# A change to a kernel

A Trainium2 kernel in Tile for eight cores. Each change is traced through the code before it is run; then its result is given, and at the end why.

## The inputs

From the reference program:

~~~python
kernel_name = 'mk_sandwich_d1_jaxref_r8_2fe901'
~~~

The reference program's inputs, by name, type and shape, before any split over the cores:

~~~text
L0_attn_x: bfloat16 [1, 2048, 128]
L0_attn_Wq: bfloat16 [128, 128]
L0_attn_Wk: bfloat16 [128, 128]
L0_attn_Wv: bfloat16 [128, 128]
L0_attn_gq: bfloat16 [8]
L0_attn_gk: bfloat16 [8]
L0_attn_Wo: bfloat16 [128, 128]
L0_attn_bo: bfloat16 [128]
L0_attn_ln_w: bfloat16 [128]
L0_attn_ln_b: bfloat16 [128]
L0_ffn_ln_gamma: bfloat16 [128]
L0_ffn_ln_beta: bfloat16 [128]
L0_ffn_router_w: bfloat16 [128, 8]
L0_ffn_gate_up_w: bfloat16 [8, 128, 1024]
L0_ffn_down_w: bfloat16 [8, 512, 128]
L0_ffn_shared_gate_up_w: bfloat16 [128, 256]
L0_ffn_shared_down_w: bfloat16 [128, 128]
~~~

## The kernel

This version passes the check below.

~~~python
import math
import numpy as np
import concourse.bass as bass
import concourse.tile as tile
from concourse import mybir
F32 = mybir.dt.float32
BF16 = mybir.dt.bfloat16
F16 = mybir.dt.float16
ACT = mybir.ActivationFunctionType
ALU = mybir.AluOpType
AX = mybir.AxisListType
NCORES = 8
D = 128
H = 16
HD = 8
TOK = 256
NT = TOK // 128
THRESH = 0.29514
SHARP = 15.0
EPS = 1e-5
E = 8
F = 512
FC = F // 128
SIG10 = 1.0 / (1.0 + math.exp(-10.0))
SIGM10 = 1.0 / (1.0 + math.exp(10.0))
ALL = [list(range(NCORES))]
GROUPS = [(0, 0, 64), (0, 64, 64), (1, 0, 64), (1, 64, 32), (1, 96, 32)]
SLOTS = 4
def input_shard_spec():
    return {"L0_attn_x": (None, ("core_a", "core_b", "hbm"), None)}
def kernel(tc, ins, outs):
    nc = tc.nc
    out = outs[0]
    pid = nc.vector.partition_id()
    NG = len(GROUPS)
    eye = np.eye(128, dtype=np.float16)
    hm = np.zeros((128, H, 32), np.float16)
    for p in range(128):
        hm[p, p // HD, :] = 1.0
    rep = np.zeros((128, 128), np.float16)
    for p in range(128):
        rep[p % HD, p] = 1.0
    iot = np.tile(np.arange(E, dtype=np.float16), (128, 1))
    eye_d = nc.inline_tensor(eye, name="eye_table")
    c16_d = nc.inline_tensor(np.concatenate([rep, hm.reshape(128, -1), iot], axis=1), name="c16_table")
    with (
        tc.sbuf_pool(name="const", bufs=1) as cst,
        tc.sbuf_pool(name="work", bufs=2) as wk,
        tc.sbuf_pool(name="sig", bufs=4) as sgp,
        tc.psum_pool(name="ps_s", bufs=3) as ps_s,
        tc.psum_pool(name="ps_m", bufs=1) as ps_m,
        tc.sbuf_pool(name="gath", bufs=1) as gp,
        tc.manual_schedule(engines={mybir.EngineType.PE, mybir.EngineType.Activation, mybir.EngineType.DVE, mybir.EngineType.Pool}),
    ):
        x_sb = cst.tile([128, NT, D], BF16, name="x_sb")
        nc.sync.dma_start(out=x_sb[:], in_=ins["L0_attn_x"][0].rearrange("(n p) d -> p n d", p=128))
        ident = cst.tile([128, 128], F16, name="ident")
        nc.scalar.dma_start(out=ident[:], in_=eye_d[:])
        wall = cst.tile([128, 3, D], BF16, name="wall")
        nc.sync.dma_start(out=wall[:, 1, :], in_=ins["L0_attn_Wk"][:, :])
        nc.scalar.dma_start(out=wall[:, 0, :], in_=ins["L0_attn_Wq"][:, :])
        lnwb = cst.tile([128, 2], BF16, name="lnwb")
        nc.sync.dma_start(out=lnwb[:, 0:1], in_=ins["L0_attn_ln_w"][:].rearrange("(p o) -> p o", o=1))
        nc.sync.dma_start(out=lnwb[:, 1:2], in_=ins["L0_attn_ln_b"][:].rearrange("(p o) -> p o", o=1))
        consts = cst.tile([128, 128 + H * 32 + E], F16, name="consts")
        nc.sync.dma_start(out=consts[:], in_=c16_d[:])
        nc.sync.dma_start(out=wall[:, 2, :], in_=ins["L0_attn_Wv"][:, :])
        rep_t = consts[0:HD, 0:128]
        hmask = consts[:, 128 : 128 + H * 32].rearrange("p (h q) -> p h q", h=H)
        iota = consts[:, 128 + H * 32 :]
        g8 = cst.tile([HD, 2], BF16, name="g8")
        nc.gpsimd.dma_start(out=g8[:, 0:1], in_=ins["L0_attn_gq"][:].rearrange("(p o) -> p o", o=1))
        nc.gpsimd.dma_start(out=g8[:, 1:2], in_=ins["L0_attn_gk"][:].rearrange("(p o) -> p o", o=1))
        mhalf = cst.tile([128, 1], F32, name="mhalf")
        nc.gpsimd.memset(mhalf[:], -0.5)
        ones = cst.tile([128, 128], F16, name="ones")
        nc.gpsimd.memset(ones[:], 1.0)
        mine = gp.tile([128, 2 * TOK], F16, name="mine")
        every = gp.tile([128, NCORES, 2 * TOK], F16, name="every")
        fin = gp.tile([128, NT, D], BF16, name="fin")
        evs = [gp.tile([m, NCORES, D], BF16, name=f"ev{g}") for g, (n, p0, m) in enumerate(GROUPS)]
        ccm = tc.collective(replica_groups=ALL, shared_outs=[every[:]] + [e[:] for e in evs], sems=1 + NG)
        cc = ccm.__enter__()
        warm = wk.tile([128, 1], F32, name="warm")
        nc.scalar.activation(out=warm[:], in_=ones[:, 0:1], func=ACT.Sqrt)
        st = wk.tile([128, NT, 6], F32, name="st")
        mv = cst.tile([128, NT, 2], F32, name="mv")
        xch = wk.tile([128, NT, D], F16, name="xch")
        for n in range(NT):
            nc.vector.bn_stats(out=st[:, n, :], in_=x_sb[:, n, :])
        for n in range(NT):
            nc.vector.bn_aggr(out=mv[:, n, :], in_=st[:, n, :])
        for n in range(NT):
            nc.vector.tensor_scalar(out=xch[:, n, :], in0=x_sb[:, n, :], scalar1=mv[:, n, 0:1], scalar2=None, op0=ALU.subtract)
        va = wk.tile([128, 2, NT], F32, name="va")
        nc.vector.tensor_scalar(out=va[:, 1, :], in0=mv[:, :, 1], scalar1=1.0 + EPS, scalar2=EPS * EPS, op0=ALU.mult, op1=ALU.add)
        nc.vector.tensor_scalar(out=va[:, 0, :], in0=mv[:, :, 1], scalar1=EPS, scalar2=None, op0=ALU.add)
        sd = wk.tile([128, 2, NT], F32, name="sd")
        nc.scalar.activation(out=sd[:], in_=va[:], func=ACT.Sqrt)
        xT_ps = ps_s.tile([128, NT, 128], F16, name="xT_ps", tag="s")
        xT = wk.tile([128, NT, 128], F16, name="xT")
        xTs = wk.tile([128, NT, 128], F16, name="xTs")
        for n in range(NT):
            nc.tensor.transpose(xT_ps[:, n, :], xch[:, n, :], ident[:])
        for n in range(NT):
            nc.vector.tensor_scalar(out=xTs[:, n, :], in0=xT_ps[:, n, :], scalar1=lnwb[:, 0:1], scalar2=None, op0=ALU.mult)
            if n == 0:
                sdh = wk.tile([128, NT], F16, name="sdh")
                nc.vector.tensor_copy(out=sdh[:], in_=sd[:, 1, :])
        sdT_ps = ps_m.tile([1, NT, 128], F16, name="sdT_ps", tag="m")
        for n in range(NT):
            nc.tensor.transpose(sdT_ps[:, n, :], sdh[:, n : n + 1], ident[:])
        sdT = wk.tile([1, NT, 128], F16, name="sdT")
        nc.vector.tensor_copy(out=sdT[:], in_=sdT_ps[:])
        bq_ps = ps_m.tile([1, 2 * D], F32, name="bq_ps", tag="acc")
        qk_ps = ps_s.tile([128, NT, 512], F32, name="qk_ps", tag="s")
        nc.tensor.matmul(qk_ps[:, 0, 0 : 2 * D], lhsT=xTs[:, 0, :], rhs=wall[:, 0:2, :], start=True, stop=False)
        nc.tensor.matmul(bq_ps[:], lhsT=lnwb[:, 1:2], rhs=wall[:, 0:2, :], start=True, stop=True)
        nc.tensor.matmul(qk_ps[:, 1, 0 : 2 * D], lhsT=xTs[:, 1, :], rhs=wall[:, 0:2, :], start=True, stop=False)
        bq = wk.tile([1, 2 * D], F16, name="bq")
        nc.scalar.copy(out=bq[:], in_=bq_ps[:])
        for n in range(NT):
            nc.tensor.matmul(qk_ps[:, n, 0 : 2 * D], lhsT=sdT[:, n, :], rhs=bq[:], start=False, stop=True)
        rs = cst.tile([128, 2, NT], F32, name="rs")
        nc.vector.reciprocal(out=rs[:], in_=sd[:])
        lim12 = wk.tile([128, NT], F32, name="lim12")
        nc.vector.tensor_scalar(out=lim12[:], in0=rs[:, 1, :], scalar1=1e12, scalar2=None, op0=ALU.mult)
        qT = cst.tile([128, TOK], F16, name="qT")
        sq = wk.tile([128, NT, 2 * H, HD], F32, name="sq")
        ss = wk.tile([128, NT, 2 * H], F32, name="ss")
        nrm = wk.tile([128, NT, 2 * H], F32, name="nrm")
        rn = wk.tile([128, NT, 2 * H], F32, name="rn")
        qkh = wk.tile([128, NT, 2 * H, HD], F16, name="qkh")
        dummy = wk.tile([128, 1], F32, name="dummy")
        qmg = [cst.tile([128, H, m], F16, name=f"qm{g}") for g, (n, p0, m) in enumerate(GROUPS)]
        def make_qm(g, h0, h1):
            n, p0, m = GROUPS[g]
            a = m // 32
            nc.vector.tensor_tensor(
                out=qmg[g][:, h0:h1, :].rearrange("p h (a q) -> p h a q", q=32),
                in0=qT[:, n * 128 + p0 : n * 128 + p0 + m].rearrange("p (o a q) -> p o a q", o=1, q=32).to_broadcast([128, h1 - h0, a, 32]),
                in1=hmask[:, h0:h1, :].unsqueeze(2).to_broadcast([128, h1 - h0, a, 32]),
                op=ALU.mult,
            )
        gk_ps = ps_s.tile([128, NT, D], F32, name="gk_ps", tag="s")
        v_sb = wk.tile([128, NT, D], F32, name="v_sb")
        bd = cst.tile([128, 2, H, HD], F16, name="bd")
        def l2_scale(n):
            nc.vector.scalar_tensor_tensor(
                out=qkh[:, n],
                in0=rn[:, n, :].unsqueeze(2).to_broadcast([128, 2 * H, HD]),
                scalar=lim12[:, n : n + 1],
                in1=qk_ps[:, n, 0 : 2 * D].rearrange("p (h d) -> p h d", d=HD),
                op0=ALU.min,
                op1=ALU.mult,
            )
        def l2_transpose(n):
            qkT_ps = ps_m.tile([128, 2, 128], F16, name="qkT_ps", tag="m")
            for t in (0, 1):
                nc.tensor.transpose(qkT_ps[:, t, :], qkh[:, n, t * H : (t + 1) * H, :].rearrange("p h d -> p (h d)"), ident[:])
            return qkT_ps
        def l2_copy(n, qkT_ps):
            nc.vector.tensor_copy(out=qT[:, n * 128 : (n + 1) * 128], in_=qkT_ps[:, 0, :])
            nc.vector.tensor_copy(out=mine[:, n * 128 : (n + 1) * 128], in_=qkT_ps[:, 1, :])
        for n in range(NT):
            nc.scalar.activation(out=sq[:, n].rearrange("p a b -> p (a b)"), in_=qk_ps[:, n, 0 : 2 * D], func=ACT.Square)
            nc.vector.tensor_reduce(out=ss[:, n, :], in_=sq[:, n], axis=AX.X, op=ALU.add)
        for n in range(NT):
            nc.scalar.activation(out=nrm[:, n, :], in_=ss[:, n, :], func=ACT.Sqrt)
        nc.scalar.activation(out=dummy[:], in_=nrm[:, NT - 1, 0:1], func=ACT.Sigmoid)
        nc.scalar.copy(out=xT[:], in_=xT_ps[:])
        nc.vector.reciprocal(out=rn[:, 0, :], in_=nrm[:, 0, :])
        l2_scale(0)
        gcol_ps = ps_m.tile([128, 2], F32, name="gcol_ps", tag="acc")
        nc.tensor.matmul(gcol_ps[:], lhsT=rep_t, rhs=g8[:], start=True, stop=True)
        gcol = cst.tile([128, 2], F32, name="gcol")
        t0_ps = l2_transpose(0)
        nc.vector.reciprocal(out=rn[:, 1, :], in_=nrm[:, 1, :])
        l2_copy(0, t0_ps)
        make_qm(0, 0, 8)
        make_qm(0, 8, 16)
        l2_scale(1)
        nc.vector.tensor_copy(out=gcol[:], in_=gcol_ps[:])
        for t in (1, 0):
            nc.vector.tensor_scalar(out=bd[:, t], in0=hmask[:, :, 0:HD], scalar1=gcol[:, t : t + 1], scalar2=None, op0=ALU.mult)
        flags = {"started": False}
        accs = {}
        kv = [mine] + [None] * (NCORES - 1)
        def unit_list(g, js):
            m = GROUPS[g][2]
            kts = [(j, n) for j in js for n in range(NT)]
            cols = [(j, n, c) for j, n in kts for c in range(0, H * m, 512)]
            return [(g, cols[i : i + 2]) for i in range(0, len(cols), 2)]
        def emit_s(u):
            g, cols = u
            ps = ps_s.tile([128, 2, 512], F32, name="s_ps", tag="s")
            q = qmg[g][:].rearrange("p h q -> p (h q)")
            for k, (j, n, c) in enumerate(cols):
                nc.tensor.matmul(ps[:, k, :], lhsT=kv[j][:, n * 128 : (n + 1) * 128], rhs=q[:, c : c + 512], start=True, stop=True)
            sg = sgp.tile([128, 2, 512], F16, name="sg")
            nc.scalar.activation(out=sg[:], in_=ps[:], func=ACT.Sigmoid, bias=-SHARP * THRESH, scale=SHARP)
            return sg
        def emit_av(u, sg):
            g, cols = u
            m = GROUPS[g][2]
            w = HD * (128 // m)
            acc = accs["acc"]
            for k, (j, n, c) in enumerate(cols):
                for b in range(4):
                    i = c // 128 + b
                    nc.tensor.matmul(
                        acc[:, g % SLOTS, i * w : (i + 1) * w],
                        lhsT=sg[:, k, b * 128 : (b + 1) * 128],
                        rhs=kv[j][:, TOK + n * 128 + i * w : TOK + n * 128 + (i + 1) * w],
                        start=not flags["started"],
                        stop=True,
                        skip_group_check=True,
                    )
                    flags["started"] = True
        EARLY = 2
        sched = []
        for g in range(EARLY):
            sched += [(u, False) for u in unit_list(g, [0])]
        NEARLY = len(sched)
        for g in range(NG):
            us = unit_list(g, range(0 if g >= EARLY else 1, NCORES))
            sched += [(u, i == len(us) - 1) for i, u in enumerate(us)]
        pend = []
        def push_s(i):
            u, last = sched[i]
            pend.append((u, emit_s(u), last))
        for n in range(NT):
            nc.tensor.matmul(qk_ps[:, n, 2 * D : 3 * D], lhsT=xT[:, n, :], rhs=wall[:, 2, :], start=True, stop=True)
        t1_ps = l2_transpose(1)
        push_s(0)
        l2_copy(1, t1_ps)
        for n in range(NT):
            nc.vector.tensor_scalar(out=v_sb[:, n, :], in0=qk_ps[:, n, 2 * D : 3 * D], scalar1=rs[:, 0, n : n + 1], scalar2=None, op0=ALU.mult)
        for n in range(NT):
            nc.tensor.matmul(gk_ps[:, n, :], lhsT=mine[:, n * 128 : (n + 1) * 128], rhs=bd[:, 1].rearrange("p h d -> p (h d)"), start=True, stop=True)
        nc.vector.tensor_tensor(out=mine[:, TOK:], in0=gk_ps[:].rearrange("p n d -> p (n d)"), in1=v_sb[:].rearrange("p n d -> p (n d)"), op=ALU.mult)
        inc = cc.remote_dma_broadcast_einops(every[:], mine[:], remote_sem=cc.sems[0], repeat="R p f -> S p R f")
        cc.wait_inc(cc.sems[0], inc, acquire=[every[:]])
        accs["acc"] = ps_m.tile([128, SLOTS, D], F32, name="acc", tag="acc")
        make_qm(1, 0, H)
        for i in range(1, NEARLY):
            push_s(i)
            if len(pend) > 2:
                pu, psg, pl = pend.pop(0)
                emit_av(pu, psg)
        last_copy = None
        for j in range(1, NCORES):
            t = cst.tile([128, 2 * TOK], F16, name=f"kv{j}")
            last_copy = nc.vector.tensor_copy(out=t[:], in_=every[:, bass.ds((pid + j) % NCORES, 1), :].rearrange("p o f -> p (o f)"))
            kv[j] = t
        def later(d):
            tc.add_manual_dep(d.ins, last_copy.ins.name, mybir.DependencyInfo(mybir.DependencyClass.Sync, mybir.DependencyReason.DATA), reason="after the gather")
        def load(shape, src, name, dt=BF16):
            t = cst.tile(shape, dt, name=name)
            later(nc.sync.dma_start(out=t[:], in_=src))
            return t
        hpms = sorted({128 // m for _, _, m in GROUPS})
        wor = {}
        for hpm in hpms:
            wt = cst.tile([128 // hpm, hpm, D], BF16, name=f"wor{hpm}")
            for i in range(H // hpm):
                later(
                    nc.sync.dma_start(
                        out=wt[i * HD : (i + 1) * HD, :, :],
                        in_=ins["L0_attn_Wo"][i * hpm * HD : (i + 1) * hpm * HD, :].rearrange("(hh d) o -> d hh o", hh=hpm),
                    )
                )
            wor[hpm] = wt
        bob = load([128, D], ins["L0_attn_bo"][:].partition_broadcast(128), "bob")
        gbb = cst.tile([128, 2], BF16, name="gbb")
        later(nc.sync.dma_start(out=gbb[:, 0:1], in_=ins["L0_ffn_ln_gamma"][:].rearrange("(p o) -> p o", o=1)))
        later(nc.sync.dma_start(out=gbb[:, 1:2], in_=ins["L0_ffn_ln_beta"][:].rearrange("(p o) -> p o", o=1)))
        rw = load([128, E], ins["L0_ffn_router_w"][:, :], "rw")
        sgu = load([128, 256], ins["L0_ffn_shared_gate_up_w"][:, :], "sgu")
        sdn = load([128, D], ins["L0_ffn_shared_down_w"][:, :], "sdn")
        guw = cst.tile([128, E, 2 * F], BF16, name="guw")
        dnw = cst.tile([128, E, FC, D], BF16, name="dnw")
        for e in range(E):
            later(nc.sync.dma_start(out=guw[:, e, :], in_=ins["L0_ffn_gate_up_w"][e]))
            later(nc.sync.dma_start(out=dnw[:, e, :, :], in_=ins["L0_ffn_down_w"][e].rearrange("(c p) d -> p c d", p=128)))
        wog, bdp, gTg = {}, {}, []
        xc = cst.tile([128, NT, D], F32, name="xc")
        boc = cst.tile([128, D], F32, name="boc")
        def setup():
            yield
            for n in range(NT):
                nc.vector.tensor_scalar(out=xc[:, n, :], in0=x_sb[:, n, :], scalar1=mv[:, n, 0:1], scalar2=None, op0=ALU.subtract)
            for hpm in hpms:
                bdp[hpm] = cst.tile([128, hpm, H // hpm, HD], F16, name=f"bdp{hpm}")
                nc.vector.tensor_copy(out=bdp[hpm][:], in_=bd[:, 0].rearrange("p (i hh) d -> p hh i d", hh=hpm))
            yield
            for g, (n, p0, m) in enumerate(GROUPS):
                yield
                hpm = 128 // m
                if g >= EARLY:
                    make_qm(g, 0, H)
                gt_ps = ps_m.tile([128, 128], F32, name="gt_ps", tag="m")
                gT = cst.tile([m, hpm, m], F32, name=f"gT{g}")
                for hh in range(hpm):
                    nc.tensor.matmul(
                        gt_ps[:m, hh * m : (hh + 1) * m],
                        lhsT=bdp[hpm][:, hh].rearrange("p i d -> p (i d)"),
                        rhs=qT[:, n * 128 + p0 : n * 128 + p0 + m],
                        start=True,
                        stop=True,
                    )
                nc.vector.tensor_copy(out=gT[:].rearrange("p a b -> p (a b)"), in_=gt_ps[:m, :])
                gTg.append(gT)
            for _ in range(4):
                yield
            for hpm in hpms:
                p = 128 // hpm
                wom = wk.tile([128, hpm], F32, name="wom", tag=f"wom{hpm}")
                nc.vector.tensor_reduce(out=wom[:p], in_=wor[hpm][:], axis=AX.X, op=ALU.add)
                nc.vector.tensor_scalar(out=wom[:p], in0=wom[:p], scalar1=1.0 / D, scalar2=None, op0=ALU.mult)
                wt = cst.tile([p, hpm, D], F16, name=f"wog{hpm}")
                nc.vector.tensor_tensor(out=wt[:], in0=wor[hpm][:], in1=wom[:p].unsqueeze(2).to_broadcast([p, hpm, D]), op=ALU.subtract)
                wog[hpm] = wt
            bom = wk.tile([128, 1], F32, name="bom")
            nc.vector.tensor_reduce(out=bom[:], in_=bob[:], axis=AX.X, op=ALU.add)
            nc.vector.tensor_scalar(out=bom[:], in0=bom[:], scalar1=1.0 / D, scalar2=None, op0=ALU.mult)
            nc.vector.tensor_scalar(out=boc[:], in0=bob[:], scalar1=bom[:], scalar2=None, op0=ALU.subtract)
        def rest(g, tail):
            n, p0, m = GROUPS[g]
            hpm = 128 // m
            P = slice(p0, p0 + m)
            acc = accs["acc"]
            cg = wk.tile([128, m], F16, name="cg", tag="cg")
            for hh in range(hpm):
                nc.vector.tensor_copy(
                    out=cg[hh * m : (hh + 1) * m, :].rearrange("p (i d) -> p i d", d=HD),
                    in_=acc[hh * m : (hh + 1) * m, g % SLOTS, :].rearrange("p (i hh d) -> p hh i d", hh=hpm, d=HD)[:, hh],
                )
            if g + SLOTS < NG:
                nc.vector.memset(acc[:, g % SLOTS, :], 0.0)
            yield
            cT_ps = ps_m.tile([128, 128], F16, name="cT_ps", tag="m")
            nc.tensor.transpose(cT_ps[:m, :], cg[:], ident)
            cT = wk.tile([128, hpm, m], F16, name="cT", tag="cT")
            nc.vector.tensor_tensor(out=cT[:m], in0=cT_ps[:m, :].rearrange("p (a b) -> p a b", a=hpm), in1=gTg[g][:], op=ALU.mult)
            yield
            a_ps = ps_m.tile([128, D], F32, name="a_ps", tag="m")
            for hh in range(hpm):
                nc.tensor.matmul(a_ps[P, :], lhsT=cT[:m, hh, :], rhs=wog[hpm][:, hh, :], start=hh == 0, stop=hh == hpm - 1)
            a = wk.tile([128, D], F32, name="a", tag=f"a{g}", bufs=1)
            nc.vector.tensor_tensor(out=a[P], in0=a_ps[P, :], in1=boc[P], op=ALU.add)
            yield
            s = wk.tile([128, 2], F32, name="s12", tag=f"s12{g}", bufs=1)
            junk = wk.tile([128, 2, D], F32, name="junk", tag="junk")
            nc.vector.scalar_tensor_tensor(out=junk[P, 0], in0=a[P], scalar=1.0 / D, in1=a[P], op0=ALU.mult, op1=ALU.mult, accum_out=s[P, 0:1])
            nc.vector.scalar_tensor_tensor(out=junk[P, 1], in0=a[P], scalar=2.0 / D, in1=xc[P, n, :], op0=ALU.mult, op1=ALU.mult, accum_out=s[P, 1:2])
            v1 = wk.tile([128, 1], F32, name="v1", tag="v1")
            nc.gpsimd.tensor_scalar(out=v1[P], in0=s[P, 0:1], scalar1=1.0, scalar2=EPS, op0=ALU.mult, op1=ALU.add)
            r1 = wk.tile([128, 1], F32, name="r1", tag="r1")
            nc.gpsimd.tensor_tensor(out=r1[P], in0=v1[P], in1=mhalf[P], op=ALU.pow)
            yield
            v2 = wk.tile([128, 2], F32, name="v2", tag="v2")
            nc.vector.scalar_tensor_tensor(out=v2[P, 0:1], in0=s[P, 0:1], scalar=r1[P], in1=s[P, 1:2], op0=ALU.mult, op1=ALU.add)
            nc.vector.scalar_tensor_tensor(out=v2[P, 1:2], in0=v2[P, 0:1], scalar=r1[P], in1=mv[P, n, 1:2], op0=ALU.mult, op1=ALU.add)
            r2 = wk.tile([128, 2], F32, name="r2", tag="r2")
            nc.gpsimd.tensor_scalar(out=r2[P, 0:1], in0=v2[P, 1:2], scalar1=1.0 + EPS, scalar2=EPS * EPS, op0=ALU.mult, op1=ALU.add)
            nc.gpsimd.tensor_tensor(out=r2[P, 1:2], in0=r2[P, 0:1], in1=mhalf[P], op=ALU.pow)
            x1c = wk.tile([128, D], F32, name="x1c", tag=f"x1c{g}", bufs=1)
            nc.vector.scalar_tensor_tensor(out=x1c[P], in0=a[P], scalar=r1[P], in1=xc[P, n, :], op0=ALU.mult, op1=ALU.add)
            yield
            xb = wk.tile([128, D], F16, name="xb", tag="xb")
            nc.vector.tensor_scalar(out=xb[P], in0=x1c[P], scalar1=r2[P, 1:2], scalar2=None, op0=ALU.mult)
            yield
            bT_ps = ps_m.tile([128, 128], F16, name="bT_ps", tag="m")
            nc.tensor.transpose(bT_ps[:, :m], xb[P], ident[P, p0 : p0 + m])
            bT = wk.tile([128, 128], F16, name="bT", tag=f"bT{g}", bufs=1)
            nc.vector.tensor_scalar(out=bT[:, :m], in0=bT_ps[:, :m], scalar1=gbb[:, 0:1], scalar2=gbb[:, 1:2], op0=ALU.mult, op1=ALU.add)
            yield
            combT = wk.tile([128, E, 128], F16, name="bTc", tag=f"bTc{g}", bufs=1)
            def gate_mm(gu, es):
                nf = FC if es[0] < E else 1
                for k, e in enumerate(es):
                    for f in range(nf):
                        lw = guw[:, e, f * 128 : (f + 1) * 128] if e < E else sgu[:, 0:128]
                        o = (k * nf + f) * m
                        nc.tensor.matmul(gu[:, 0, o : o + m], lhsT=lw, rhs=bT[:, :m], start=True, stop=True)
            def up_mm(gu, es):
                nf = FC if es[0] < E else 1
                for k, e in enumerate(es):
                    for f in range(nf):
                        lw = guw[:, e, F + f * 128 : F + (f + 1) * 128] if e < E else sgu[:, 128:256]
                        o = (k * nf + f) * m
                        nc.tensor.matmul(gu[:, 1, o : o + m], lhsT=lw, rhs=combT[:, e, :m] if e < E else bT[:, :m], start=True, stop=True)
            def sig_part(gu, w):
                sgm = wk.tile([128, 512], F16, name="sgm", tag="sgm")
                nc.scalar.activation(out=sgm[:, :w], in_=gu[:, 0, :w], func=ACT.Sigmoid)
                nc.vector.tensor_scalar(out=sgm[:, :w], in0=sgm[:, :w], scalar1=SIGM10, scalar2=None, op0=ALU.max)
                b = wk.tile([128, 512], F16, name="b", tag="b")
                nc.vector.scalar_tensor_tensor(out=b[:, :w], in0=gu[:, 0, :w], scalar=-10.0, in1=sgm[:, :w], op0=ALU.max, op1=ALU.mult)
                return b
            def h_part(gu, b, w):
                h = wk.tile([128, 512], BF16, name="h", tag=f"h{g}", bufs=3)
                nc.vector.scalar_tensor_tensor(out=h[:, :w], in0=b[:, :w], scalar=10.0 * SIG10, in1=gu[:, 1, :w], op0=ALU.min, op1=ALU.mult)
                return h
            def router():
                l_ps = ps_m.tile([128, E], F32, name="l_ps", tag="m")
                nc.tensor.matmul(l_ps[P], lhsT=bT[:, :m], rhs=rw[:], start=True, stop=True)
                mx = wk.tile([128, 8], F32, name="mx", tag="mx")
                nc.vector.max(out=mx[P], in_=l_ps[P])
                ix = wk.tile([128, 8], mybir.dt.uint32, name="ix", tag="ix")
                nc.vector.max_index(out=ix[P], in_max=mx[P], in_values=l_ps[P])
                ixf = wk.tile([128, 2], F32, name="ixf", tag="ixf")
                nc.vector.tensor_copy(out=ixf[P], in_=ix[P, 0:2])
                return mx, ixf
            def router_weights(mx, ixf):
                w2 = wk.tile([128, 2], F32, name="w2", tag="w2")
                nc.scalar.activation(out=w2[P, 0:1], in_=mx[P, 1:2], func=ACT.Sigmoid, bias=mx[P, 0:1], scale=-1.0)
                nc.scalar.activation(out=w2[P, 1:2], in_=mx[P, 0:1], func=ACT.Sigmoid, bias=mx[P, 1:2], scale=-1.0)
                cm = wk.tile([128, 2, E], F32, name="cm", tag="cm")
                for i in range(2):
                    nc.vector.tensor_scalar(out=cm[P, i], in0=iota[P], scalar1=ixf[P, i : i + 1], scalar2=w2[P, i : i + 1], op0=ALU.is_equal, op1=ALU.mult)
                comb = wk.tile([128, E], F16, name="comb", tag="comb")
                nc.vector.tensor_tensor(out=comb[P], in0=cm[P, 0], in1=cm[P, 1], op=ALU.add)
                dg = wk.tile([128, E, 128], F16, name="dg", tag="dg")
                nc.vector.tensor_tensor(
                    out=dg[P, :, :m],
                    in0=comb[P].unsqueeze(2).to_broadcast([m, E, m]),
                    in1=ident[P, p0 : p0 + m].rearrange("p (o q) -> p o q", o=1).to_broadcast([m, E, m]),
                    op=ALU.mult,
                )
                return dg
            def spread(dg):
                cb = ps_m.tile([128, 512], F32, name="cb", tag="m")
                cbv = cb[:, : E * m].rearrange("p (e q) -> p e q", e=E)
                nc.tensor.matmul(cbv, lhsT=ones[P, :], rhs=dg[P, :, :m], start=True, stop=True)
                nc.vector.tensor_tensor(
                    out=combT[:, :, :m],
                    in0=cbv,
                    in1=bT[:, :m].rearrange("p (o q) -> p o q", o=1).to_broadcast([128, E, m]),
                    op=ALU.mult,
                )
            be = 128 // m
            batches = [[E]] + [list(range(i, i + be)) for i in range(0, E, be)]
            ffn = None
            bursts = []
            pend_y = []
            def y_burst():
                nonlocal ffn
                mm = []
                for es, h in pend_y:
                    nf = FC if es[0] < E else 1
                    for k, e in enumerate(es):
                        for f in range(nf):
                            o = (k * nf + f) * m
                            mm.append((h[:, o : o + m], dnw[:, e, f, :] if e < E else sdn[:]))
                pend_y.clear()
                y = ps_m.tile([128, D], F32, name="y_ps", tag="m")
                for i, (l, r) in enumerate(mm):
                    nc.tensor.matmul(y[P, :], lhsT=l, rhs=r, start=i == 0, stop=i == len(mm) - 1)
                new = wk.tile([128, D], F32, name="ffn", tag=f"ffn{g}", bufs=2)
                if ffn is None:
                    nc.vector.tensor_copy(out=new[P], in_=y[P, :])
                else:
                    nc.vector.tensor_tensor(out=new[P], in0=y[P, :], in1=ffn[P], op=ALU.add)
                ffn = new
            nmm = 0
            rt = router()
            yield
            dg = router_weights(*rt)
            yield
            ready = []
            for i, es in enumerate(batches):
                w = len(es) * (FC if es[0] < E else 1) * m
                gu = ps_s.tile([128, 2, 512], F32, name="gu_ps", tag="s")
                gate_mm(gu, es)
                if i == 1:
                    spread(dg)
                up_mm(gu, es)
                if nmm >= 16:
                    y_burst()
                    nmm = 0
                b = sig_part(gu, w)
                pend_y.append((es, h_part(gu, b, w)))
                nmm += w // m
                yield
                yield
            y_burst()
            yield
            st6 = wk.tile([128, 6], F32, name="st6", tag="st6")
            nc.vector.bn_stats(out=st6[P], in_=ffn[P])
            m2 = wk.tile([128, 2], F32, name="m2", tag="m2")
            nc.vector.bn_aggr(out=m2[P], in_=st6[P])
            r3 = wk.tile([128, 2], F32, name="r3", tag="r3")
            nc.gpsimd.tensor_scalar(out=r3[P, 0:1], in0=m2[P, 1:2], scalar1=1.0, scalar2=EPS, op0=ALU.mult, op1=ALU.add)
            nc.gpsimd.tensor_tensor(out=r3[P, 1:2], in0=r3[P, 0:1], in1=mhalf[P], op=ALU.pow)
            xr = wk.tile([128, D], F32, name="xr", tag=f"xr{g}", bufs=1)
            nc.vector.tensor_scalar(out=xr[P], in0=x1c[P], scalar1=mv[P, n, 0:1], scalar2=None, op0=ALU.add)
            yield
            z = wk.tile([128, D], F32, name="z", tag="z")
            nc.vector.tensor_scalar(out=z[P], in0=ffn[P], scalar1=m2[P, 0:1], scalar2=r3[P, 1:2], op0=ALU.subtract, op1=ALU.mult)
            nc.vector.tensor_tensor(out=fin[P, n, :], in0=z[P], in1=xr[P], op=ALU.add)
            yield
            if not tail:
                yield
            ev = evs[g]
            k = cc.remote_dma_broadcast_einops(ev[:], fin[P, n, :], remote_sem=cc.sems[1 + g], repeat="R p f -> S p R f")
            cc.wait_inc(cc.sems[1 + g], k, acquire=[ev[:]])
            nc.sync.dma_start(out=out[0].rearrange("(r t) d -> t r d", r=NCORES)[n * 128 + p0 : n * 128 + p0 + m], in_=ev[:])
        running = [setup()]
        def step():
            for r in list(running):
                if next(r, "end") == "end":
                    running.remove(r)
        def pop_av():
            pu, psg, pl = pend.pop(0)
            emit_av(pu, psg)
            if pl:
                running.append(rest(pu[0], pu[0] == NG - 1))
        for i in range(NEARLY, len(sched)):
            push_s(i)
            if len(pend) > 2:
                pop_av()
            step()
        while pend:
            pop_av()
        while running:
            step()
        ccm.__exit__(None, None, None)
~~~

## The check

Each version is built for the chip and then run in the instruction-level simulator with its race detector on. The run must end, and the outputs must be finite and agree with the reference within bounds. A version can fail by a data race, a semaphore race, a deadlock, NaN or inf, wrong values, a read of memory that it has not written, or a refusal by the build. The simulator fills memory that was never written with NaN and refuses most reads of bytes that still belong to an earlier tile. Tile gives a tile its slot at its first write; tiles of one tag take their slots in the order in which the code first writes them, while other ready work may be reordered; a deadlock over slots is found when the kernel is built.

## Change 1, to the kernel above

~~~diff
--- before.py
+++ after.py
@@ -24,7 +24,7 @@
 SIG10 = 1.0 / (1.0 + math.exp(-10.0))
 SIGM10 = 1.0 / (1.0 + math.exp(10.0))
 ALL = [list(range(NCORES))]
-GROUPS = [(0, 0, 64), (0, 64, 64), (1, 0, 64), (1, 64, 32), (1, 96, 32)]
+GROUPS = [(0, 0, 64), (0, 64, 64), (1, 0, 64), (1, 64, 64)]
 SLOTS = 4
 def input_shard_spec():
     return {"L0_attn_x": (None, ("core_a", "core_b", "hbm"), None)}
@@ -336,8 +336,6 @@
                     out=cg[hh * m : (hh + 1) * m, :].rearrange("p (i d) -> p i d", d=HD),
                     in_=acc[hh * m : (hh + 1) * m, g % SLOTS, :].rearrange("p (i hh d) -> p hh i d", hh=hpm, d=HD)[:, hh],
                 )
-            if g + SLOTS < NG:
-                nc.vector.memset(acc[:, g % SLOTS, :], 0.0)
             yield
             cT_ps = ps_m.tile([128, 128], F16, name="cT_ps", tag="m")
             nc.tensor.transpose(cT_ps[:m, :], cg[:], ident)
@@ -349,7 +347,6 @@
                 nc.tensor.matmul(a_ps[P, :], lhsT=cT[:m, hh, :], rhs=wog[hpm][:, hh, :], start=hh == 0, stop=hh == hpm - 1)
             a = wk.tile([128, D], F32, name="a", tag=f"a{g}", bufs=1)
             nc.vector.tensor_tensor(out=a[P], in0=a_ps[P, :], in1=boc[P], op=ALU.add)
-            yield
             s = wk.tile([128, 2], F32, name="s12", tag=f"s12{g}", bufs=1)
             junk = wk.tile([128, 2, D], F32, name="junk", tag="junk")
             nc.vector.scalar_tensor_tensor(out=junk[P, 0], in0=a[P], scalar=1.0 / D, in1=a[P], op0=ALU.mult, op1=ALU.mult, accum_out=s[P, 0:1])
@@ -391,15 +388,17 @@
                         lw = guw[:, e, F + f * 128 : F + (f + 1) * 128] if e < E else sgu[:, 128:256]
                         o = (k * nf + f) * m
                         nc.tensor.matmul(gu[:, 1, o : o + m], lhsT=lw, rhs=combT[:, e, :m] if e < E else bT[:, :m], start=True, stop=True)
-            def sig_part(gu, w):
-                sgm = wk.tile([128, 512], F16, name="sgm", tag="sgm")
+            def sigma(gu, w):
+                sgm = wk.tile([128, 512], F16, name="sgm", tag=f"sgm{g}", bufs=3)
                 nc.scalar.activation(out=sgm[:, :w], in_=gu[:, 0, :w], func=ACT.Sigmoid)
+                return sgm
+            def b_part(gu, sgm, w):
                 nc.vector.tensor_scalar(out=sgm[:, :w], in0=sgm[:, :w], scalar1=SIGM10, scalar2=None, op0=ALU.max)
-                b = wk.tile([128, 512], F16, name="b", tag="b")
+                b = wk.tile([128, 512], F16, name="b", tag="b", bufs=4)
                 nc.vector.scalar_tensor_tensor(out=b[:, :w], in0=gu[:, 0, :w], scalar=-10.0, in1=sgm[:, :w], op0=ALU.max, op1=ALU.mult)
                 return b
             def h_part(gu, b, w):
-                h = wk.tile([128, 512], BF16, name="h", tag=f"h{g}", bufs=3)
+                h = wk.tile([128, 512], BF16, name="h", tag=f"h{g}", bufs=5)
                 nc.vector.scalar_tensor_tensor(out=h[:, :w], in0=b[:, :w], scalar=10.0 * SIG10, in1=gu[:, 1, :w], op0=ALU.min, op1=ALU.mult)
                 return h
             def router():
@@ -441,51 +440,81 @@
                 )
             be = 128 // m
             batches = [[E]] + [list(range(i, i + be)) for i in range(0, E, be)]
-            ffn = None
-            bursts = []
-            pend_y = []
-            def y_burst():
-                nonlocal ffn
-                mm = []
-                for es, h in pend_y:
+            hs = []
+            def y_mms():
+                for es, h in hs:
                     nf = FC if es[0] < E else 1
                     for k, e in enumerate(es):
                         for f in range(nf):
                             o = (k * nf + f) * m
-                            mm.append((h[:, o : o + m], dnw[:, e, f, :] if e < E else sdn[:]))
-                pend_y.clear()
-                y = ps_m.tile([128, D], F32, name="y_ps", tag="m")
-                for i, (l, r) in enumerate(mm):
-                    nc.tensor.matmul(y[P, :], lhsT=l, rhs=r, start=i == 0, stop=i == len(mm) - 1)
-                new = wk.tile([128, D], F32, name="ffn", tag=f"ffn{g}", bufs=2)
-                if ffn is None:
-                    nc.vector.tensor_copy(out=new[P], in_=y[P, :])
-                else:
-                    nc.vector.tensor_tensor(out=new[P], in0=y[P, :], in1=ffn[P], op=ALU.add)
-                ffn = new
-            nmm = 0
+                            yield h[:, o : o + m], dnw[:, e, f, :] if e < E else sdn[:]
+            def width(es):
+                return len(es) * (FC if es[0] < E else 1) * m
+            def new_gu():
+                return ps_s.tile([128, 2, 512], F32, name="gu_ps", tag="s")
             rt = router()
-            yield
-            dg = router_weights(*rt)
-            yield
-            ready = []
-            for i, es in enumerate(batches):
-                w = len(es) * (FC if es[0] < E else 1) * m
-                gu = ps_s.tile([128, 2, 512], F32, name="gu_ps", tag="s")
-                gate_mm(gu, es)
-                if i == 1:
-                    spread(dg)
-                up_mm(gu, es)
-                if nmm >= 16:
-                    y_burst()
-                    nmm = 0
-                b = sig_part(gu, w)
-                pend_y.append((es, h_part(gu, b, w)))
-                nmm += w // m
-                yield
-                yield
-            y_burst()
-            yield
+            if not tail:
+                gu = new_gu()
+                gate_mm(gu, batches[0])
+                up_mm(gu, batches[0])
+                sgm = sigma(gu, width(batches[0]))
+                yield
+                dg = router_weights(*rt)
+                hs.append((batches[0], h_part(gu, b_part(gu, sgm, width(batches[0])), width(batches[0]))))
+                yield
+                spread(dg)
+                yield
+                prev = None
+                for es in batches[1:]:
+                    gu = new_gu()
+                    gate_mm(gu, es)
+                    up_mm(gu, es)
+                    sgm = sigma(gu, width(es))
+                    if prev is not None:
+                        pe_, pg, ps_ = prev
+                        hs.append((pe_, h_part(pg, b_part(pg, ps_, width(pe_)), width(pe_))))
+                    prev = (es, gu, sgm)
+                    yield
+                pe_, pg, ps_ = prev
+                hs.append((pe_, h_part(pg, b_part(pg, ps_, width(pe_)), width(pe_))))
+                yield
+                yT_ps = ps_m.tile([128, 128], F32, name="yT_ps", tag="m")
+                mms = list(y_mms())
+                for i, (h, wd) in enumerate(mms):
+                    nc.tensor.matmul(yT_ps[:, :m], lhsT=wd, rhs=h, start=i == 0, stop=i == len(mms) - 1)
+                yT = wk.tile([128, 128], F16, name="yT", tag="yT")
+                nc.vector.tensor_copy(out=yT[:, :m], in_=yT_ps[:, :m])
+                yield
+                ffn = ps_m.tile([128, 128], F16, name="ffn_ps", tag="m")
+                nc.tensor.transpose(ffn[P], yT[:, :m], ident[:])
+            else:
+                gus = []
+                for es in batches[:3]:
+                    gu = new_gu()
+                    gate_mm(gu, es)
+                    gus.append(gu)
+                up_mm(gus[0], batches[0])
+                sgs = [sigma(gus[0], width(batches[0]))]
+                dg = router_weights(*rt)
+                sgs += [sigma(gus[i], width(batches[i])) for i in (1, 2)]
+                bs = [b_part(gus[0], sgs[0], width(batches[0]))]
+                spread(dg)
+                bs.append(b_part(gus[1], sgs[1], width(batches[1])))
+                for i, es in enumerate(batches):
+                    if 1 <= i < 3:
+                        up_mm(gus[i], es)
+                    elif i >= 3:
+                        gus.append(new_gu())
+                        gate_mm(gus[i], es)
+                        up_mm(gus[i], es)
+                        sgs.append(sigma(gus[i], width(es)))
+                    if len(bs) <= i:
+                        bs.append(b_part(gus[i], sgs[i], width(es)))
+                    hs.append((es, h_part(gus[i], bs[i], width(es))))
+                ffn = ps_m.tile([128, 128], F32, name="y_ps", tag="m")
+                mms = list(y_mms())
+                for i, (h, wd) in enumerate(mms):
+                    nc.tensor.matmul(ffn[P, :], lhsT=h, rhs=wd, start=i == 0, stop=i == len(mms) - 1)
             st6 = wk.tile([128, 6], F32, name="st6", tag="st6")
             nc.vector.bn_stats(out=st6[P], in_=ffn[P])
             m2 = wk.tile([128, 2], F32, name="m2", tag="m2")
@@ -493,13 +522,12 @@
             r3 = wk.tile([128, 2], F32, name="r3", tag="r3")
             nc.gpsimd.tensor_scalar(out=r3[P, 0:1], in0=m2[P, 1:2], scalar1=1.0, scalar2=EPS, op0=ALU.mult, op1=ALU.add)
             nc.gpsimd.tensor_tensor(out=r3[P, 1:2], in0=r3[P, 0:1], in1=mhalf[P], op=ALU.pow)
-            xr = wk.tile([128, D], F32, name="xr", tag=f"xr{g}", bufs=1)
+            xr = wk.tile([128, D], F32, name="xr", tag="xr")
             nc.vector.tensor_scalar(out=xr[P], in0=x1c[P], scalar1=mv[P, n, 0:1], scalar2=None, op0=ALU.add)
             yield
             z = wk.tile([128, D], F32, name="z", tag="z")
             nc.vector.tensor_scalar(out=z[P], in0=ffn[P], scalar1=m2[P, 0:1], scalar2=r3[P, 1:2], op0=ALU.subtract, op1=ALU.mult)
             nc.vector.tensor_tensor(out=fin[P, n, :], in0=z[P], in1=xr[P], op=ALU.add)
-            yield
             if not tail:
                 yield
             ev = evs[g]
@@ -515,12 +543,14 @@
             pu, psg, pl = pend.pop(0)
             emit_av(pu, psg)
             if pl:
-                running.append(rest(pu[0], pu[0] == NG - 1))
+                r = rest(pu[0], pu[0] == NG - 1)
+                next(r)
+                running.append(r)
         for i in range(NEARLY, len(sched)):
             push_s(i)
+            step()
             if len(pend) > 2:
                 pop_av()
-            step()
         while pend:
             pop_av()
         while running:
~~~

### Trace

1. The diff, hunk by hunk.
 - `GROUPS` goes from five entries to four, all with m=64, so NG=4, `hpms`=[2] and sems=5.
 - `rest` loses the `memset` of `acc`.
 - `rest` loses the yield after `a`.
 - `sig_part` is split into `sigma` (tag `sgm{g}`, bufs 3) and `b_part` (tag `b`, bufs 4). `h{g}` goes to 5 bufs.
 - The FFN body is split into a non-tail path, which builds `yT_ps` and then an F16 `ffn_ps` (both ps_m tag "m"), and a tail path with three open `gu` tiles (tag "s").
 - `xr` takes the shared tag "xr" with 2 bufs, and one yield before the send goes.
 - The driver runs `next(r)` when a generator is created, and `step()` now precedes `pop_av()`.

2. Groups. For m=64, H*m=1024, so each (j, n) gives two 512-column pieces, which is one unit. The early list is 2+2 units, so NEARLY=4. Groups 0 and 1 then have 14 units each and groups 2 and 3 have 16 each, for 64 in all. The last-unit indices are 17, 31, 47 and 63. `GROUPS[3]` covers tokens 64 to 127 of n=1, so all rows stay covered.

3. Removed memset. Is an `acc` slot used twice? `g % SLOTS` with g=0..3 gives four distinct slots, and the old condition `g + SLOTS < NG` is 4<4 at g=0. No slot is reused. One `start` clears the bank's bits, and the later groups' columns are overwritten at first touch, as the Trainium skill's PSUM page describes for disjoint columns. This closes.

4. Operands of the new y path. `yT_ps[:, :m]` takes lhsT=wd [128,128] and rhs=h [128,64], so the output is [128,64] F32. `yT` is F16. The transpose of `yT[:, :m]` by `ident` gives [64,128] F16 in `ffn[P]`, the same dtype as its input. DVE reads it from PSUM as one PSUM operand per instruction, and the skill's PSUM page allows any read dtype. These are legal, and the rows P match `x1c[P]` and `fin[P]`.

5. Tag "s", three slots. In the non-tail loop, `gu` stays open as `prev` while `push_s` takes one slot and the next `new_gu` takes another. `h_part` of `prev` is emitted right after the next `sigma`, before the following `push_s`. With slots A (gu1), B (s_ps) and C (gu2), gu1's last reader is already in the stream when the next s_ps wants A. On the tail path, three `gu` tiles are open and the fourth is taken at i=3, after `h_part` for i=0 has been emitted. Both rotations close.

6. `sgm`, `h` and `b`. The tail has five batches. `h{g}` holds five, read together by `y_mms`, so it is exactly enough. At i=3 `sgs` reuses the slot of `sgs[0]`, whose reader `b_part` came earlier. `bs` has at most two live entries ahead. These close.

7. Tag "m" has one slot (`ps_m` bufs=1). Which "m" tiles now live across a yield? `cT_ps`, `a_ps`, `bT_ps`, `l_ps`, `cb` and `yT_ps` are read by DVE inside their own segment. `ffn` on the non-tail path is different. It is written by `nc.tensor.transpose(ffn[P], yT[:, :m], ident[:])` and read by `bn_stats`. After a `yield` it is read again by `nc.vector.tensor_scalar(out=z[P], in0=ffn[P], ...`. In the old code `ffn` there was an SBUF tile of `wk`. The question is whether another generator writes an "m" tile between those two segments.

8. Segments of non-tail `rest`, counted by yields: 0 cg; 1 cT; 2 a through r1; 3 v2 through x1c; 4 xb; 5 bT; 6 router and the first gu; 7 router weights; 8 spread; 9 to 12 the four batches; 13 the last h; 14 yT; 15 `ffn` transpose through `xr`; 16 `z` and `fin`; 17 send.

9. Timing. After the early loop, units 2 and 3 are pending: push 0, push 1, push 2 with pop 0, push 3 with pop 1. Main trip k pushes unit 3+k, steps, then pops unit k+1. Unit 17 is popped at k=16, so r0 runs segment 0 there and segment s at the step of k=16+s. Segment 15 falls at k=31 and segment 16 at k=32. Unit 31 is popped at k=30, so r1 runs segment 0 there and segment 1 at k=31. `setup` has ended long before: two yields, four group yields and four more.

10. Trip k=31. `running` is [r0, r1]. r0 writes `ffn_ps` into slot "m", then reads it with `bn_stats` and yields. r1 then emits `nc.tensor.transpose(cT_ps[:m, :], cg[:], ident)` into the same single slot, followed on DVE by the multiply that reads `cT_ps`. Only at k=32 does r0 emit `z`, the last read of `ffn`.

11. Does anything order this without a cycle? `cT_ps` can take its slot only once `ffn` is released, and the release depends on every accessor, `z` included. `z` stands behind the `cT` multiply in the DVE stream, and that multiply needs the `cT_ps` transpose on PE. `manual_schedule` names PE and DVE, so both keep the written order, and the skill's PSUM page states that VectorE's queue is strict FIFO. The cycle is: transpose waits for `z`, `z` waits behind `cT`, and `cT` waits for the transpose.

12. Other groups. r1's segment 15 is at k=45 and its segment 16 in the step of k=46, before unit 47 is popped at k=46, so that pair is clear. r2 reaches segment 14 at k=60. Units 62 and 63 are then popped and r3 runs segment 0. The first closing step runs r2's segment 15 and then r3's segment 1, which is the same cycle again.

13. Remaining places. `xr` with two bufs is read one segment after its write. The removed yields only shift the segments already counted. Each `evs[g]` keeps its own semaphore.

14. Weighing. The arithmetic, the `acc` slots and the "s" rotation hold. The single "m" slot is held by `ffn` over a yield in which the next group needs it, first at k=31. That is certain from the written order rather than a matter of timing. The forecast is a slot deadlock, found when the kernel is built.

Verdict before the run: it deadlocks (chance of passing: 6 in 100).

### Result

The version deadlocked.

~~~text
concourse.bass_interp.DeadlockException: Deadlock detected!
Tile cT_ps_976 (needed by I-977, InstMatmult from kernel.py::341) is waiting for a slot of tag 'm' of pool 'ps_m' (bufs=1); all of that tag's slots are held by ffn_ps_965.
If the tiles on a line above must be live at the same time, raise bufs= for their tag or give some of them another tag.
Core 0, ins I-979, InstTensorTensor from kernel.py::343 deadlocked waiting for instruction I-977, InstMatmult from kernel.py::341 to complete in instruction I-979
Core 0, ins I-980, InstMatmult from kernel.py::211 deadlocked waiting for instruction I-977, InstMatmult from kernel.py::341 to start in instruction I-980
Core 0, ins I-981, InstMatmult from kernel.py::211 deadlocked waiting for instruction I-980, InstMatmult from kernel.py::211 to start in instruction I-981
Core 0, ins I-982, InstMatmult from kernel.py::211 deadlocked waiting for instruction I-981, InstMatmult from kernel.py::211 to start in instruction I-982
Core 0, ins I-984, InstMatmult from kernel.py::211 deadlocked waiting for instruction I-981, InstMatmult from kernels/ti
~~~

## Trying a fix

Steps 7, 10 and 11 found it: `cT_ps_976` is r1's tile, `ffn_ps_965` r0's, in the one slot of tag 'm'. I-977 is the transpose, I-979 the `cT` multiply ahead of `z`. The last read of `ffn` can go before the yield; PSUM has no bank for another buffer.

~~~diff
--- before.py
+++ after.py
@@ -525,5 +525,4 @@
             xr = wk.tile([128, D], F32, name="xr", tag="xr")
             nc.vector.tensor_scalar(out=xr[P], in0=x1c[P], scalar1=mv[P, n, 0:1], scalar2=None, op0=ALU.add)
-            yield
             z = wk.tile([128, D], F32, name="z", tag="z")
             nc.vector.tensor_scalar(out=z[P], in0=ffn[P], scalar1=m2[P, 0:1], scalar2=r3[P, 1:2], op0=ALU.subtract, op1=ALU.mult)
~~~

With the yield gone, `z` is written before r1's `cT_ps` transpose at k=31 and before r3's in the first closing step, so each `ffn` releases slot 'm' without needing a later instruction. `z` waits only for `r3` from Pool, whose inputs come earlier. No tile or space is added. What remains is a second fault hidden by the deadlock: the F16 rounding of `yT`, or the tail's three open `gu` tiles, whose rotation closes on a recount. Chance of passing: 88 in 100.

The patched version passed the check.

The run confirms that the patched version builds and gives right values in the simulator; it was not run on a chip. The patch cures the fault; `z` now stands ahead of the next generator's instructions on the vector engine, so these come behind its wait for `r3`. The tail loses its `yield` too, without need. A copy of `ffn` to SBUF before the `yield`, with `z` reading the copy, would also free the slot.

## Why change 1 failed

The rule, from the code and the message: a tile in a tag with one slot holds it until its last reader. When that reader lies behind a `yield` and another generator first writes the tag in between, that write waits for the reader. The build deadlocks if the reader in turn stands behind an instruction that needs that write, as `z` stands behind the `cT` multiply in the order that `tc.manual_schedule` keeps on the vector engine. The kernel before the change was protected because `y_burst` consumed each `y_ps` at once into an SBUF `ffn` of `wk`, so no PSUM tile of tag "m" crossed a `yield`.

On a chip. The build stops while the instructions are being ordered, so no program exists and nothing reaches a chip.

The trace in hindsight. Steps 7 to 11 decided it, and they hold. Recounted: 64 units, last indices 17, 31, 47 and 63, group 0's segment 15 and group 1's segment 1 both at k=31, setup's ten yields, five batches for five `h` slots. Step 11 inferred from `manual_schedule` that the written order holds; the result bears it out. Step 7 leaves out the tail's `y_ps`, which also crossed a `yield`; that was harmless because the last group then runs alone. Step 12's second collision, groups 2 and 3, never showed by itself, since the build stopped at the first; the patched version lacks it, because `z` now stands in the segment of the transpose.

To carry over. When interleaved generators share a tag with one slot, find each tile's last reader and check whether a `yield` lies before it at which another generator first writes that tag, with an instruction that needs the new tile placed ahead of the reader on the same in-order engine.
